# A change to a kernel

A Trainium2 kernel in Tile. Each change is traced through the code before it is run; then its result is given, and at the end why.

## The inputs

The reference program's inputs, by name, type and shape:

~~~text
x: float32 [128, 32, 512]
itok_B_78_3631: int32 [128]
L0_cond_log_dt: float32 [32]
L0_cond_C: float32 [32, 64, 2]
L0_cond_log_A_real: float32 [32, 64]
L0_cond_A_imag: float32 [32, 64]
L0_cond_D: float32 [32]
L0_ffn_gate_w: float32 [16, 512]
L0_ffn_bias: float32 [16]
L0_ffn_Wg: float32 [16, 256, 512]
L0_ffn_Wu: float32 [16, 256, 512]
L0_ffn_Wd: float32 [16, 512, 256]
L0_ffn_Sg: float32 [256, 512]
L0_ffn_Su: float32 [256, 512]
L0_ffn_Sd: float32 [512, 256]
~~~

## The kernel

This version passes the check below.

~~~python
import math
from contextlib import ExitStack
import numpy as np
import concourse.bass as bass
import concourse.tile as tile
from concourse import mybir
from concourse.masks import make_identity
from concourse._compat import with_exitstack
F32 = mybir.dt.float32
BF16 = mybir.dt.bfloat16
F16 = mybir.dt.float16
I32 = mybir.dt.int32
AF = mybir.ActivationFunctionType
ALU = mybir.AluOpType
AX = mybir.AxisListType
PSUM = bass.MemoryType.PSUM
SYNC = mybir.DependencyInfo(mybir.DependencyClass.Sync, mybir.DependencyReason.DATA)
P = 128
B, H, L, N = 128, 32, 512, 64
E, TOPK, I = 16, 4, 256
KT = L // P
IT = I // P
HB = 4
NB = H // HB
RB = 2
TB = HB * P
NC2 = H * N // P
PAD = P
YW = L + E
R = 8
SPARE = 16
ONE_HOTS = 32
AHEAD = 4
NT = (B * H * TOPK - E) // P + E
NT_MIN = B * H * TOPK // P
WSZ = 2 * KT * I + IT * L
TWO_PI = 2.0 * math.pi
C1 = 6.28125
C2 = math.floor((TWO_PI - C1) * 2.0**20) / 2.0**20
C3 = TWO_PI - C1 - C2
LN2_1 = 45426.0 / 65536.0
LN2_2 = math.log(2.0) - LN2_1
SERIES = [1.0 / math.factorial(n) for n in range(7, 0, -1)]
LA, LB = 32, 16
ROUND = 1.5 * 2.0**23
@with_exitstack
def ssm_moe_kernel(
    ctx: ExitStack,
    tc: tile.TileContext,
    x: bass.AP,
    x_t: bass.AP,
    length: bass.AP,
    log_dt: bass.AP,
    c_ri: bass.AP,
    log_a: bass.AP,
    a_imag: bass.AP,
    d_skip: bass.AP,
    gate_w: bass.AP,
    bias: bass.AP,
    w_all: bass.AP,
    out: bass.AP,
):
    nc = tc.nc
    WD = 2 * KT * I
    const = ctx.enter_context(tc.tile_pool(name="const", bufs=1))
    big = ctx.enter_context(tc.tile_pool(name="big", bufs=1))
    xp = ctx.enter_context(tc.tile_pool(name="xp", bufs=2))
    fp = ctx.enter_context(tc.tile_pool(name="fp", bufs=2))
    sp = ctx.enter_context(tc.tile_pool(name="sp", bufs=2))
    d1 = ctx.enter_context(tc.tile_pool(name="d1", bufs=1, space=bass.MemoryType.DRAM))
    ps_m = ctx.enter_context(tc.tile_pool(name="ps_m", bufs=2, space=PSUM))
    ps_g = ctx.enter_context(tc.tile_pool(name="ps_g", bufs=2, space=PSUM))
    ps_u = ctx.enter_context(tc.tile_pool(name="ps_u", bufs=2, space=PSUM))
    ps_o = ctx.enter_context(tc.tile_pool(name="ps_o", bufs=2, space=PSUM))
    conv = ctx.enter_context(ExitStack())
    ks1 = conv.enter_context(tc.tile_pool(name="ks1", bufs=1))
    yp = conv.enter_context(tc.tile_pool(name="yp", bufs=2))
    def small(name, shape, src, dtype=F32):
        t = const.tile(shape, dtype, tag=name, name=name)
        nc.sync.dma_start(out=t, in_=src)
        return t
    logs = const.tile([P, 2, NC2], F32, tag="logs", name="logs")
    for j in range(2):
        nc.sync.dma_start(
            out=logs[j * N : (j + 1) * N, 0, :], in_=log_dt[j].partition_broadcast(N)
        )
    nc.sync.dma_start(out=logs[:, 1, :], in_=log_a)
    aim = small("aim", [P, NC2], a_imag)
    cc = small("cc", [P, 2, NC2], c_ri)
    dsk = const.tile([LA, H, LB], F32, tag="dsk", name="dsk")
    nc.gpsimd.memset(dsk, 0.0)
    nc.sync.dma_start(out=dsk[LA - 1 : LA, :, LB - 1], in_=d_skip)
    len_row_i = small("len_row_i", [P, B], length.partition_broadcast(P), I32)
    len_col_i = small("len_col_i", [P, 1], length.unsqueeze(1), I32)
    bias_b = small("bias_b", [P, E], bias.partition_broadcast(P))
    gw = small("gw", [P, KT, E], gate_w)
    store = big.tile([P, 3 * WSZ + KT * H * P], F32, tag="store", name="store")
    yT = store[:, 2 * WSZ : 2 * WSZ + KT * H * P].rearrange(
        "p (n k t) -> p n k t", n=NB, k=KT
    )
    w_sh = store[:, 2 * WSZ + KT * H * P :]
    ring_flat = store[:, : R * WSZ]
    y_rows = d1.tile([B * H, YW], F32, tag="y_rows", name="y_rows")
    y_bh = y_rows.rearrange("(b h) w -> b h w", h=H)
    out_bh = out[: B * H, :].rearrange("(b h) l -> b h l", h=H)
    def load_xt(tb):
        t = xp.tile([P, KT, HB, P], F32, tag="x", name=f"xt{tb}")
        nc.sync.dma_start(out=t, in_=x_t[tb])
        return t
    def load_x(tb, name):
        t = xp.tile([P, HB, L], F32, tag="x", name=f"{name}{tb}")
        nc.sync.dma_start(out=t, in_=x[:, tb * HB : (tb + 1) * HB, :])
        return t
    ident = const.tile([P, P], F32, tag="ident", name="ident")
    make_identity(nc, ident)
    def iota(name, pattern, base, mult=0, shape=None):
        t = const.tile(shape or [P, pattern[0][1]], F32, tag=name, name=name)
        nc.gpsimd.iota(
            t,
            pattern,
            base=base,
            channel_multiplier=mult,
            allow_small_or_imprecise_dtypes=True,
        )
        return t
    lpos = iota("lpos", [[-1, L]], L - 1)
    cpos = iota("cpos", [[1, P]], 0)
    tpos = iota("tpos", [[1, NT]], 0)
    epos = iota("epos", [[1, E]], 0)
    ppos = iota("ppos", [[0, 1]], 0, 1)
    lab = const.tile([P, LA + LB], F32, tag="lab", name="lab")
    for part, n, step in ((lab[:, :LA], LA, LB), (lab[:, LA:], LB, 1)):
        nc.gpsimd.iota(
            part,
            [[-step, n]],
            base=step * (n - 1),
            channel_multiplier=0,
            allow_small_or_imprecise_dtypes=True,
        )
    half_pi = const.tile([P, 1], F32, tag="half_pi", name="half_pi")
    nc.gpsimd.memset(half_pi, math.pi / 2)
    ones = const.tile([P, P], BF16, tag="ones", name="ones")
    nc.gpsimd.memset(ones, 1.0)
    upto = const.tile([E, E], BF16, tag="upto", name="upto")
    nc.gpsimd.memset(upto, 1.0)
    nc.gpsimd.affine_select(
        out=upto,
        in_=upto,
        compare_op=ALU.is_ge,
        fill=0.0,
        base=0,
        pattern=[[1, E]],
        channel_multiplier=-1,
    )
    less = const.tile([E, P], BF16, tag="less", name="less")
    nc.gpsimd.memset(less, -float(KT - 1))
    run_on = const.tile([P, E, H], F32, tag="run_on", name="run_on")
    nc.gpsimd.memset(run_on, 1.0)
    nc.gpsimd.memset(run_on[:, :, 0:1], 0.0)
    run_e = const.tile([P, RB * HB, E], F32, tag="run_e", name="run_e")
    nc.gpsimd.memset(run_e, 1.0)
    nc.gpsimd.memset(run_e[:, :, 0:1], 0.0)
    len_col = const.tile([P, 1], F32, tag="len_col", name="len_col")
    nc.vector.tensor_copy(len_col, len_col_i)
    key_row = const.tile([P, B], F32, tag="key_row", name="key_row")
    nc.vector.tensor_copy(key_row, len_row_i)
    key_col = const.tile([P, 1], F32, tag="key_col", name="key_col")
    for key, raw, own in ((key_row, key_row, cpos), (key_col, len_col, ppos)):
        nc.vector.tensor_scalar(key, raw, 0.0, float(L), ALU.max, ALU.min)
        nc.vector.scalar_tensor_tensor(key, key, float(P), own, ALU.mult, ALU.subtract)
    longer = const.tile([P, B], BF16, tag="longer", name="longer")
    nc.vector.tensor_scalar(longer, key_row, key_col, None, ALU.is_lt)
    reach = const.tile([P, KT], BF16, tag="reach", name="reach")
    nc.vector.memset(reach, 1.0)
    for n in range(1, KT):
        nc.vector.tensor_scalar(
            reach[:, n : n + 1], len_col, float(n * P), None, ALU.is_gt
        )
    within = const.tile([P, L], F32, tag="within", name="within")
    nc.vector.tensor_scalar(within, lpos, len_col, None, ALU.is_lt)
    def ptile(name):
        return const.tile([P, NC2], F32, tag=name, name=name)
    def reduce_angle(r, k):
        nc.vector.tensor_scalar(k, r, 1.0 / TWO_PI, ROUND, ALU.mult, ALU.add)
        nc.vector.tensor_scalar(k, k, ROUND, None, ALU.subtract)
        for part in (C1, C2, C3):
            nc.vector.scalar_tensor_tensor(r, k, -part, r, ALU.mult, ALU.add)
        nc.vector.tensor_scalar(r, r, -math.pi, math.pi, ALU.max, ALU.min)
    def exp_parts(v, q, k, s):
        nc.vector.tensor_scalar(v, v, -87.0, 88.0, ALU.max, ALU.min)
        nc.vector.tensor_scalar(k, v, 1.0 / math.log(2.0), ROUND, ALU.mult, ALU.add)
        nc.vector.tensor_scalar(k, k, ROUND, None, ALU.subtract)
        for part in (LN2_1, LN2_2):
            nc.vector.scalar_tensor_tensor(v, k, -part, v, ALU.mult, ALU.add)
        nc.vector.tensor_scalar(q, v, SERIES[0], None, ALU.mult)
        for c in SERIES[1:]:
            nc.vector.scalar_tensor_tensor(q, q, c, v, ALU.add, ALU.mult)
        nc.vector.tensor_scalar(s, k, 127.0, 2.0**23, ALU.add, ALU.mult)
    def exp_into(dst, v, name):
        shape = list(v.shape)
        k, q = (ks1.tile(shape, F32, tag=f"exp_{t}", name=f"{name}_{t}") for t in "kq")
        s = ks1.tile(shape, I32, tag="exp_s", name=f"{name}_s")
        exp_parts(v, q, k, s)
        nc.vector.scalar_tensor_tensor(dst, q, 1.0, s.bitcast(F32), ALU.add, ALU.mult)
    NX = LA + LB
    CHUNKS = ((0, 2), (2, 4), (6, 4), (10, 6))
    NMAX = max(n for _, n in CHUNKS)
    WMAX = NMAX * NX
    def wide(name, w, dtype=F32, most=WMAX):
        return ks1.tile([P, most], dtype, tag=name, name=f"{name}{w}")[:, :w]
    dn = const.tile([P, 2, NC2], F32, tag="dn", name="dn")
    exp_into(dn.rearrange("p a c -> p (a c)"), logs.rearrange("p a c -> p (a c)"), "dn")
    dt, nar = dn[:, 0, :], dn[:, 1, :]
    dta_r, dta_i = ptile("dta_r"), ptile("dta_i")
    nc.vector.scalar_tensor_tensor(dta_r, nar, -1.0, dt, ALU.mult, ALU.mult)
    nc.vector.tensor_mul(dta_i, aim, dt)
    f_r = ks1.tile([P, NC2, 2, LB], F32, tag="f_r", name="f_r")
    f_i = ks1.tile([P, NC2, 2, LB], F32, tag="f_i", name="f_i")
    nc.gpsimd.memset(f_r, 0.0)
    nc.gpsimd.memset(f_i, 0.0)
    zero = const.tile([2 * NMAX, PAD], F32, tag="zero", name="zero")
    nc.gpsimd.memset(zero, 0.0)
    def waves(c0, n, lead):
        w = lead + n * NX
        v, r, k, q = (wide(t, w) for t in ("wv", "wr", "wk", "wq"))
        s, mag = wide("ws", w, I32), wide("wm", w)
        def pairs(t):
            return t[:, lead:].rearrange("p (c x) -> p c x", x=NX)
        by_l = lab.unsqueeze(1).to_broadcast([P, n, NX])
        nc.vector.tensor_mul(
            pairs(r), by_l, dta_i[:, c0 : c0 + n].unsqueeze(2).to_broadcast([P, n, NX])
        )
        nc.gpsimd.tensor_mul(
            pairs(v), by_l, dta_r[:, c0 : c0 + n].unsqueeze(2).to_broadcast([P, n, NX])
        )
        if lead:
            nc.vector.tensor_copy(r[:, :lead], dta_i)
            nc.vector.tensor_copy(v[:, :lead], dta_r)
        reduce_angle(r, k)
        nc.vector.scalar_tensor_tensor(k, r, -1.0, r, ALU.mult, ALU.max)
        nc.scalar.activation(k, k, AF.Sin, bias=half_pi, scale=-1.0)
        half = None
        if lead:
            half = ptile("half")
            nc.scalar.activation(half, r[:, :lead], AF.Sin, scale=0.5)
        nc.scalar.activation(r, r, AF.Sin)
        exp_parts(v, q, wide("we", w), s)
        s = s.bitcast(F32)
        nc.vector.scalar_tensor_tensor(mag, q, 1.0, s, ALU.add, ALU.mult)
        return tuple(pairs(t) for t in (mag, k, r)), (mag, q, s, r, half)
    first, (mag, q, s, r, half) = waves(*CHUNKS[0], NC2)
    t0, t1, t2, t3 = (ptile(f"t{i}") for i in range(4))
    ex, em1, er, ei = mag[:, :NC2], ptile("em1"), ptile("er"), ptile("ei")
    nc.vector.tensor_mul(t1, q[:, :NC2], s[:, :NC2])
    nc.vector.scalar_tensor_tensor(em1, s[:, :NC2], -1.0, t1, ALU.add, ALU.add)
    nc.vector.tensor_mul(t0, half, half)
    nc.vector.scalar_tensor_tensor(t0, t0, -2.0, ex, ALU.mult, ALU.mult)
    nc.vector.tensor_add(er, t0, em1)
    nc.vector.tensor_mul(ei, ex, r[:, :NC2])
    c_r, c_i = cc[:, 0, :], cc[:, 1, :]
    nr, ni = ptile("nr"), ptile("ni")
    nc.vector.tensor_mul(t0, c_r, er)
    nc.vector.tensor_mul(t1, c_i, ei)
    nc.vector.tensor_sub(nr, t0, t1)
    nc.vector.tensor_mul(t0, c_r, ei)
    nc.vector.tensor_mul(t1, c_i, er)
    nc.vector.tensor_add(ni, t0, t1)
    rd, m0, m1 = ptile("rd"), ptile("m0"), ptile("m1")
    nc.gpsimd.tensor_mul(m0, nar, nar)
    nc.gpsimd.tensor_mul(m1, aim, aim)
    nc.gpsimd.tensor_add(m0, m0, m1)
    nc.vector.reciprocal(rd, m0)
    nc.vector.tensor_mul(t0, ni, aim)
    nc.vector.tensor_mul(t1, nr, nar)
    nc.vector.tensor_sub(t0, t0, t1)
    nc.vector.tensor_mul(t2, ni, nar)
    nc.vector.tensor_mul(t3, nr, aim)
    nc.vector.tensor_add(t2, t2, t3)
    ct_r, ct_i = ptile("ct_r"), ptile("ct_i")
    nc.vector.scalar_tensor_tensor(ct_r, t0, 2.0, rd, ALU.mult, ALU.mult)
    nc.vector.scalar_tensor_tensor(ct_i, t2, 2.0, rd, ALU.mult, ALU.mult)
    kd_of, strip = {}, {}
    def kernels(c0, n, mag, cos, sin):
        cs = slice(c0, c0 + n)
        for j in range(2):
            rows = slice(j * N, (j + 1) * N)
            nc.vector.tensor_mul(f_r[rows, cs, j, :], cos[rows, :, LA:], mag[rows, :, LA:])
            nc.gpsimd.tensor_mul(f_i[rows, cs, j, :], sin[rows, :, LA:], mag[rows, :, LA:])
        shape = [P, n, LA]
        e_r, e_i, g_r, g_i, g_t = (
            wide(t, n * LA, most=NMAX * LA).rearrange("p (c a) -> p c a", a=LA)
            for t in ("ge_r", "ge_i", "gg_r", "gg_i", "gg_t")
        )
        nc.vector.tensor_mul(e_r, cos[:, :, :LA], mag[:, :, :LA])
        nc.gpsimd.tensor_mul(e_i, sin[:, :, :LA], mag[:, :, :LA])
        by_r = ct_r[:, cs].unsqueeze(2).to_broadcast(shape)
        by_i = ct_i[:, cs].unsqueeze(2).to_broadcast(shape)
        nc.vector.tensor_mul(g_r, e_r, by_r)
        nc.gpsimd.tensor_mul(g_t, e_i, by_i)
        nc.vector.tensor_add(g_r, g_r, g_t)
        nc.vector.tensor_mul(g_i, e_r, by_i)
        nc.gpsimd.tensor_mul(e_i, e_i, by_r)
        nc.vector.tensor_sub(g_i, g_i, e_i)
        pk = ps_o.tile([P, n, 2 * LB], F32, tag="o", name=f"pk{c0}")
        for c in range(n):
            for g, f in ((g_r, f_r), (g_i, f_i)):
                nc.tensor.matmul(
                    pk[:LA, c, :],
                    lhsT=g[:, c, :],
                    rhs=f[:, c0 + c, :, :].rearrange("p j b -> p (j b)"),
                    start=(f is f_r),
                    stop=(f is f_i),
                )
        krow = ks1.tile([LA, 2 * NMAX, LB], F32, tag="krow", name=f"krow{c0}")[:, : 2 * n, :]
        nc.vector.tensor_add(
            krow,
            pk[:LA, :, :].rearrange("a c (j b) -> a (c j) b", j=2),
            dsk[:, 2 * c0 : 2 * (c0 + n), :],
        )
        kd = d1.tile([2 * n, L + PAD], F32, tag=f"kd{c0}", name=f"kd{c0}")
        nc.sync.dma_start(out=kd[:, L:], in_=zero[: 2 * n, :])
        nc.sync.dma_start(out=kd[:, :L].rearrange("h (a b) -> a h b", a=LA), in_=krow)
        for h in range(2 * c0, 2 * (c0 + n)):
            kd_of[h] = kd[h - 2 * c0 : h - 2 * c0 + 1, :]
    def kernel_strip(tb):
        s = ks1.tile([P, HB, L], F32, tag="strip", name=f"strip{tb}", bufs=2)
        each = 1 if tb == 0 else HB
        for q in range(0, HB, each):
            kd = kd_of[tb * HB + q]
            nc.sync.dma_start(
                out=s[:, q : q + each, :],
                in_=bass.AP(kd.tensor, kd.offset, [[1, P], [PAD + L, each], [1, L]]),
            )
        strip[tb] = s
    def convolve(tb, q, xt, yb):
        h = tb * HB + q
        py = ps_g.tile([P, L], F32, tag="g", name=f"py{h}")
        for jt in range(KT):
            nc.tensor.matmul(
                py[:, : L - jt * P],
                lhsT=xt[:, jt, q, :],
                rhs=strip[tb][:, q, jt * P :],
                start=(jt == 0),
                stop=(jt == KT - 1),
            )
        nc.vector.tensor_mul(yb[:, q, :L], py, within)
        pt = ps_u.tile([P, KT, P], F32, tag="u", name=f"pt{h}")
        for kt in range(KT):
            nc.tensor.transpose(pt[:, kt, :], yb[:, q, kt * P : (kt + 1) * P], ident)
        nc.scalar.copy(yT[:, tb, :, q * P : (q + 1) * P], pt)
    sel = const.tile([P, E, H], F32, tag="sel", name="sel")
    choice = const.tile([P, H, E], F32, tag="choice", name="choice")
    pgs = {}
    def gates(tb):
        if tb % RB == 0:
            pgs[tb // RB] = ps_o.tile([P, 512], F32, tag="o", name=f"pg{tb}")
        pg = pgs[tb // RB]
        for q in range(HB):
            h = tb * HB + q
            n = h % (RB * HB)
            for lt in range(KT):
                nc.tensor.matmul(
                    pg[:, n * E : (n + 1) * E],
                    lhsT=yT[:, tb, lt, q * P : (q + 1) * P],
                    rhs=gw[:, lt, :],
                    start=(lt == 0),
                    stop=(lt == KT - 1),
                )
    def route(rb):
        nh = RB * HB
        hs = slice(rb * nh, (rb + 1) * nh)
        def stile(name, shape=(nh, E)):
            return sp.tile([P, *shape], F32, tag=name, name=f"{name}{rb}")
        def flat(t):
            return t.rearrange("p h e -> p (h e)")
        def over_e(t):
            return t.to_broadcast([P, nh, E])
        s, neg = stile("s"), stile("neg", (nh * E,))
        nc.vector.tensor_scalar(neg, pgs[rb][:, : nh * E], -1.0, None, ALU.mult)
        exp_into(neg, neg, f"sig{rb}")
        nc.vector.tensor_scalar(neg, neg, 1.0, None, ALU.add)
        nc.vector.reciprocal(flat(s), neg)
        nc.vector.tensor_add(s, s, bias_b.unsqueeze(1).to_broadcast([P, nh, E]))
        top = stile("top", (nh, 8))
        for n in range(nh):
            nc.vector.max(top[:, n, :], s[:, n, :])
        last = top[:, :, TOPK - 1 : TOPK]
        above, same, nth, free = stile("above"), stile("same"), stile("nth"), stile("free", (nh, 1))
        nc.vector.tensor_tensor(above, s, over_e(last), ALU.is_gt)
        nc.vector.tensor_tensor(same, s, over_e(last), ALU.is_equal)
        heads_run = run_e[:, :nh, :]
        nc.vector.tensor_tensor_scan(
            flat(nth), flat(heads_run), flat(same), 0.0, ALU.mult, ALU.add
        )
        nc.vector.tensor_reduce(free[:, :, 0], above, AX.X, ALU.add)
        nc.vector.tensor_scalar(free, free, -1.0, float(TOPK), ALU.mult, ALU.add)
        nc.vector.tensor_tensor(nth, nth, over_e(free), ALU.is_le)
        nc.vector.tensor_mul(same, same, nth)
        nc.vector.tensor_add(above, above, same)
        nc.vector.tensor_copy(sel[:, :, hs].rearrange("p e h -> p h e"), above)
        nc.vector.tensor_tensor_scan(
            flat(nth), flat(heads_run), flat(above), 0.0, ALU.mult, ALU.add
        )
        nc.vector.tensor_mul(choice[:, hs, :], nth, above)
        nc.vector.tensor_mul(s, s, above)
        tot = stile("tot", (nh, 1))
        nc.vector.tensor_reduce(tot[:, :, 0], s, AX.X, ALU.add)
        nc.vector.tensor_scalar(tot, tot, 1e-20, None, ALU.add)
        nc.vector.reciprocal(free, tot)
        cw = stile("cw")
        nc.vector.tensor_mul(cw, s, over_e(free))
        nc.sync.dma_start(out=y_bh[:, hs, L:], in_=cw)
    def shared(tb):
        xb = load_x(tb, "xr")
        z = fp.tile([P, IT, TB], F32, tag="z", name=f"z{tb}")
        for it in range(IT):
            pg = ps_g.tile([P, TB], F32, tag="g", name=f"g{tb}_{it}")
            pu = ps_u.tile([P, TB], F32, tag="u", name=f"u{tb}_{it}")
            for ps, w0 in ((pg, 0), (pu, I)):
                for kt in range(KT):
                    c0 = kt * 2 * I + w0 + it * P
                    nc.tensor.matmul(
                        ps,
                        lhsT=w_sh[:, c0 : c0 + P],
                        rhs=yT[:, tb, kt, :],
                        start=(kt == 0),
                        stop=(kt == KT - 1),
                    )
            sg = fp.tile([P, TB], F32, tag="sg", name=f"sg{tb}_{it}")
            nc.scalar.activation(sg, pg, AF.Silu)
            nc.vector.tensor_mul(z[:, it, :], sg, pu)
        for q in range(HB):
            po = ps_o.tile([P, L], F32, tag="o", name=f"o{tb}_{q}")
            for it in range(IT):
                c0 = WD + it * L
                nc.tensor.matmul(
                    po,
                    lhsT=z[:, it, q * P : (q + 1) * P],
                    rhs=w_sh[:, c0 : c0 + L],
                    start=(it == 0),
                    stop=(it == IT - 1),
                )
            nc.vector.tensor_add(xb[:, q, :], po, xb[:, q, :])
        return nc.sync.dma_start(out=out_bh[:, tb * HB : (tb + 1) * HB, :], in_=xb)
    def ctile(name, shape, dtype=F32):
        return cst.tile(shape, dtype, tag=name, name=name)
    def floor_div(out_, in_, by, n):
        nc.vector.tensor_scalar(
            out_, in_, 1.0 / by, -(by - 1) / (2.0 * by), ALU.mult, ALU.add
        )
        nc.vector.tensor_scalar(out_, out_, ROUND, None, ALU.add)
        nc.vector.tensor_scalar(out_, out_, ROUND, None, ALU.subtract)
    made = {}
    def slots():
        cnt = ctile("cnt", [P, E], BF16)
        cnt_f = ctile("cnt_f", [P, E])
        nc.vector.tensor_reduce(cnt_f, sel, AX.X, ALU.add)
        nc.vector.tensor_copy(cnt, cnt_f)
        yield
        pe = ps_m.tile([E, KT], F32, tag="m", name="pe")
        nc.tensor.matmul(pe, lhsT=cnt, rhs=reach, start=True, stop=True)
        many = ctile("many", [E, KT])
        nc.vector.tensor_copy(many, pe)
        nu, nu_b = ctile("nu", [E, 2]), ctile("nu_b", [E, 2], BF16)
        ntl, used = nu[:, 0:1], nu[:, 1:2]
        nc.vector.tensor_scalar(ntl, many[:, 0:1], float(P - 1), None, ALU.add)
        floor_div(ntl, ntl, P, 1)
        nc.vector.tensor_scalar(used, ntl, 0.0, None, ALU.is_gt)
        nc.vector.tensor_copy(nu_b, nu)
        pt = ps_m.tile([E, 2], F32, tag="m", name="pt_e")
        nc.tensor.matmul(pt, lhsT=upto, rhs=nu_b, start=True, stop=True)
        ends = ctile("ends", [E, 2])
        nc.vector.tensor_copy(ends, pt)
        tend, uend = ends[:, 0:1], ends[:, 1:2]
        tstart = ctile("tstart", [E, 1])
        nc.vector.tensor_sub(tstart, tend, ntl)
        first_slot = ctile("first_slot", [E, E], BF16)
        nc.vector.tensor_scalar(
            first_slot, ident[:E, :E], tstart, float(P), ALU.mult, ALU.mult
        )
        base = ps_m.tile([P, E], F32, tag="m", name="base")
        nc.tensor.matmul(base, lhsT=longer, rhs=cnt, start=True, stop=False)
        nc.tensor.matmul(base, lhsT=ones[:E, :], rhs=first_slot, start=False, stop=True)
        pos = ctile("pos", [P, E, H])
        nc.vector.tensor_tensor_scan(
            pos.rearrange("p e h -> p (e h)"),
            run_on.rearrange("p e h -> p (e h)"),
            sel.rearrange("p e h -> p (e h)"),
            0.0,
            ALU.mult,
            ALU.add,
        )
        nc.vector.tensor_sub(pos, pos, sel)
        nc.vector.tensor_add(pos, pos, base.unsqueeze(2).to_broadcast([P, E, H]))
        slot = ctile("slot", [P, TOPK, H])
        pick = ctile("pick", [P, H, E])
        for k in range(TOPK):
            nc.vector.scalar_tensor_tensor(
                pick, choice, float(k + 1), pos.rearrange("p e h -> p h e"), ALU.is_equal, ALU.mult
            )
            nc.vector.tensor_reduce(slot[:, k, :], pick, AX.X, ALU.add)
        stl, srow = ctile("stl", [P, TOPK, H]), ctile("srow", [P, TOPK, H])
        floor_div(stl, slot, P, TOPK * H)
        nc.vector.scalar_tensor_tensor(srow, stl, -float(P), slot, ALU.mult, ALU.add)
        t_e = tpos[:E, :]
        marks = ctile("marks", [E, KT + 1, NT], BF16)
        upto_n = ctile("upto_n", [E, KT - 1])
        nc.vector.tensor_scalar(
            upto_n, many[:, 1:], 1.0 / P, tstart, ALU.mult, ALU.add
        )
        nc.vector.tensor_scalar(marks[:, 0, :], t_e, tend, None, ALU.is_ge)
        nc.vector.tensor_scalar(marks[:, KT, :], t_e, tstart, None, ALU.is_lt)
        for n in range(1, KT):
            nc.vector.tensor_scalar(
                marks[:, n, :], t_e, upto_n[:, n - 1 : n], None, ALU.is_lt
            )
        used_b = ctile("used_b", [E, P], BF16)
        nc.vector.tensor_scalar(used_b, ones[:E, :], used, None, ALU.mult)
        pr = ps_m.tile([P, 3, NT], F32, tag="m", name="pr")
        nc.tensor.matmul(pr[:, 0, :], lhsT=ones[:E, :], rhs=marks[:, 0, :], start=True, stop=True)
        nc.tensor.matmul(pr[:, 1, :], lhsT=used_b, rhs=marks[:, 0, :], start=True, stop=True)
        for n in range(1, KT):
            nc.tensor.matmul(
                pr[:, 2, :], lhsT=ones[:E, :], rhs=marks[:, n, :], start=(n == 1), stop=False
            )
        nc.tensor.matmul(pr[:, 2, :], lhsT=less, rhs=marks[:, KT, :], start=False, stop=True)
        rows3 = ctile("rows3", [P, 3, NT])
        nc.scalar.copy(rows3, pr)
        num = rows3[:, 1, :]
        ntk = ctile("ntk", [P, NT], I32)
        nc.vector.tensor_scalar(ntk, rows3[:, 2, :], 1.0, None, ALU.add)
        texp = ctile("texp", [P, NT])
        nc.vector.tensor_scalar(texp, rows3[:, 0, :], float(E - 1), None, ALU.min)
        nc.vector.tensor_scalar(
            marks[:, 1, :], num[:E, :], float(R - 1), uend, ALU.add, ALU.is_ge
        )
        nc.vector.tensor_scalar(marks[:, 2, : R - 1], t_e[:, : R - 1], uend, None, ALU.is_ge)
        pl = ps_m.tile([P, 2, NT], F32, tag="m", name="pl")
        nc.tensor.matmul(pl[:, 0, :], lhsT=ones[:E, :], rhs=marks[:, 1, :], start=True, stop=True)
        nc.tensor.matmul(
            pl[:, 1, : R - 1], lhsT=ones[:E, :], rhs=marks[:, 2, : R - 1], start=True, stop=True
        )
        lexp, lexp0 = ctile("lexp", [1, NT], I32), ctile("lexp0", [1, R - 1], I32)
        nc.vector.tensor_scalar(lexp, pl[:1, 0, :], float(E - 1), None, ALU.min)
        nc.vector.tensor_scalar(lexp0, pl[:1, 1, : R - 1], float(E - 1), None, ALU.min)
        def trow(name, dtype=F32):
            return ctile(name, [1, NT], dtype)
        def mod_r(dst, src, add):
            nc.vector.tensor_scalar(
                dst, src, 1.0 / R, add / R - (R - 1) / (2.0 * R), ALU.mult, ALU.add
            )
            nc.vector.tensor_scalar(dst, dst, ROUND, None, ALU.add)
            nc.vector.tensor_scalar(dst, dst, ROUND, -float(R), ALU.subtract, ALU.mult)
            nc.vector.scalar_tensor_tensor(dst, src, float(add), dst, ALU.add, ALU.add)
        place, first = trow("place"), trow("first")
        woff, loff, load = trow("woff", I32), trow("loff", I32), trow("load", I32)
        mod_r(place, num[:1, :], 0)
        nc.vector.tensor_scalar(woff, place, float(WSZ), None, ALU.mult)
        mod_r(place, num[:1, :], R - 1)
        nc.vector.tensor_scalar(loff, place, float(WSZ), None, ALU.mult)
        nc.vector.memset(first, 1.0)
        nc.vector.tensor_tensor(first[:, 1:], num[:1, 1:], num[:1, : NT - 1], ALU.is_gt)
        nc.vector.scalar_tensor_tensor(
            load, pl[:1, 0, :], float(E), first, ALU.is_lt, ALU.mult
        )
        fresh = trow("fresh", I32)
        nc.vector.tensor_copy(fresh, first)
        full = trow("full", I32)
        nc.vector.tensor_scalar(full, rows3[:1, 0, :], float(E), None, ALU.is_lt)
        made.update(
            texp=texp, woff=woff, load=load, loff=loff, lexp=lexp, lexp0=lexp0, ntk=ntk, fresh=fresh, full=full
        )
        yield
        HALF = B * H // 2
        tok = ctile("tok", [P, H])
        nc.gpsimd.iota(
            tok,
            [[1, H]],
            base=-HALF,
            channel_multiplier=H,
            allow_small_or_imprecise_dtypes=True,
        )
        nc.vector.scalar_tensor_tensor(tok, tok, 0.0, tok, ALU.is_ge, ALU.add)
        cpos_h, tpos_h = ctile("cpos_h", [P, P], F16), ctile("tpos_h", [P, NT], F16)
        nc.vector.tensor_copy(cpos_h, cpos)
        nc.vector.tensor_copy(tpos_h, tpos)
        pa = ps_m.tile([P, NT], F32, tag="m", name="pa")
        n = 0
        for h in range(H):
            for k in range(TOPK):
                rows = sp.tile([P, P], F16, tag="rows", name=f"rows{h}_{k}", bufs=4)
                cols = sp.tile([P, NT], F16, tag="cols", name=f"cols{h}_{k}", bufs=4)
                nc.vector.tensor_scalar(
                    rows, cpos_h, srow[:, k, h : h + 1], None, ALU.is_equal
                )
                nc.vector.tensor_scalar(
                    cols,
                    tpos_h,
                    stl[:, k, h : h + 1],
                    tok[:, h : h + 1],
                    ALU.is_equal,
                    ALU.mult,
                )
                nc.tensor.matmul(
                    pa, lhsT=rows, rhs=cols, start=(n == 0), stop=(n == H * TOPK - 1)
                )
                n += 1
                if n % ONE_HOTS == 0 and n < H * TOPK:
                    yield
        empty, row, late = ctile("empty", [P, NT]), ctile("row", [P, NT]), ctile("late", [P, NT])
        get, put = ctile("get", [P, NT], I32), ctile("put", [P, NT], I32)
        nc.vector.tensor_scalar(empty, pa, 0.0, None, ALU.is_equal)
        nc.vector.tensor_scalar(late, pa, 0.0, None, ALU.is_gt)
        nc.vector.scalar_tensor_tensor(row, pa, float(HALF), late, ALU.add, ALU.subtract)
        nc.vector.tensor_copy(get, row)
        spare = ctile("spare", [P, SPARE, SPARE])
        nc.gpsimd.iota(
            spare,
            [[0, SPARE], [P, SPARE]],
            base=B * H - HALF,
            channel_multiplier=1,
            allow_small_or_imprecise_dtypes=True,
        )
        nc.vector.tensor_mul(empty, empty, spare.rearrange("p a b -> p (a b)")[:, :NT])
        nc.vector.tensor_add(put, empty, row)
        made.update(get=get, put=put)
        yield
    kernels(*CHUNKS[0], *first)
    kernel_strip(0)
    xb = load_xt(0)
    nc.sync.dma_start(out=w_sh, in_=w_all[E])
    later = list(CHUNKS[1:])
    for tb in range(NB):
        yb = yp.tile([P, HB, L], F32, tag="yb", name=f"yb{tb}")
        x_next = load_xt(tb + 1) if tb + 1 < NB else None
        for q in range(HB):
            convolve(tb, q, xb, yb)
        nc.sync.dma_start(out=y_bh[:, tb * HB : (tb + 1) * HB, :L], in_=yb)
        if later:
            c0, n = later.pop(0)
            kernels(c0, n, *waves(c0, n, 0)[0])
        if tb + 1 < NB:
            kernel_strip(tb + 1)
        gates(tb)
        if tb % RB == RB - 1:
            route(tb // RB)
        xb = x_next
    conv.close()
    cst = ctx.enter_context(tc.tile_pool(name="cst", bufs=1))
    gp = ctx.enter_context(tc.tile_pool(name="gp", bufs=2))
    def dep(of, on, why):
        tc.add_manual_dep(of.ins, on.ins.name, SYNC, reason=why)
    def load_expert(e, dst, cond=None):
        return nc.sync.dma_start(
            out=dst, in_=w_all[bass.ds(e, 1)].rearrange("o p w -> p (o w)"), cond=cond
        )
    def homes(pool, tag, shape, n):
        return [pool.tile(shape, F32, tag=tag, name=f"{tag}_{i}", bufs=n) for i in range(n)]
    def at(tiles, t):
        return tiles[t % len(tiles)]
    yg = homes(gp, "yg", [P, YW], AHEAD + 2)
    def gather(t):
        nc.gpsimd.indirect_dma_start(
            out=at(yg, t),
            out_offset=None,
            in_=y_rows[:, :],
            in_offset=bass.IndirectOffsetOnAxis(ap=made["get"][:, t : t + 1], axis=0),
        )
    def free_after(j):
        last = (max(j - 1, 0) * WSZ - 1) // (KT * TB)
        return min(last, NB - 1)
    adds, making = [], slots()
    loads = []
    gathered = 0
    next(making)
    for tb in range(NB):
        adds.append(shared(tb))
        next(making, None)
        while "get" in made and gathered < AHEAD:
            gather(gathered)
            gathered += 1
        while "lexp0" in made and len(loads) < R - 1 and free_after(len(loads)) <= tb:
            j = len(loads)
            e = nc.sync.value_load(made["lexp0"][0:1, j : j + 1], min_val=0, max_val=E - 1)
            loads.append(load_expert(e, ring_flat[:, j * WSZ : (j + 1) * WSZ]))
    put, texp, woff, load, loff, lexp, ntk, fresh, full = (
        made[t] for t in "put texp woff load loff lexp ntk fresh full".split()
    )
    w0s, k_ts = {}, {}
    yt = homes(gp, "yt", [P, KT, P], 2)
    wts = homes(gp, "wt", [P, 1], 4)
    junks = homes(gp, "junk", [P, E], 2)
    sgs = homes(gp, "sgt", [P, I], 2)
    zs = homes(gp, "zt", [P, I], 2)
    zts = homes(gp, "zT", [P, IT, P], 2)
    obs = homes(gp, "ob", [P, L], 3)
    p_t, p_gu = homes(ps_m, "m", [P, KT, P], 2), homes(ps_g, "g", [P, 2 * I], 2)
    p_z, p_o = homes(ps_u, "u", [P, IT, P], 2), homes(ps_o, "o", [P, L], 2)
    marks = {}
    def tokens(t):
        pt = at(p_t, t)
        for kt in range(KT):
            nc.tensor.transpose(pt[:, kt, :], at(yg, t)[:, kt * P : (kt + 1) * P], ident)
        nc.scalar.copy(at(yt, t), pt)
        nc.vector.scalar_tensor_tensor(
            at(junks, t),
            epos,
            texp[:, t : t + 1],
            at(yg, t)[:, L:],
            ALU.is_equal,
            ALU.mult,
            accum_out=at(wts, t),
        )
    def in_ring(t, mm):
        for other in loads[t + 1 :]:
            tc.declare_no_dep(mm.ins, other.ins, reason="another place of the ring")
        dep(mm, loads[t], "the tile's expert")
    def registers(t):
        w0s[t] = nc.tensor.value_load(
            woff[0:1, t : t + 1], min_val=0, max_val=(R - 1) * WSZ
        )
        k_ts[t] = nc.tensor.value_load(ntk[0:1, t : t + 1], min_val=1, max_val=KT)
    def inner(t):
        pgu = at(p_gu, t)
        k_t = k_ts[t]
        def products(n):
            for q in range(KT - n, KT):
                mm = nc.tensor.matmul(
                    pgu,
                    lhsT=at(yt, t)[:, q, :],
                    rhs=ring_flat[:, bass.ds(w0s[t] + q * 2 * I, 2 * I)],
                    start=(q == KT - n),
                    stop=(q == KT - 1),
                )
                in_ring(t, mm)
        with tc.If(k_t > 2) as many:
            with tc.If(k_t > 3) as all4:
                products(4)
            with all4.Else():
                products(3)
        with many.Else():
            with tc.If(k_t > 1) as two:
                products(2)
            with two.Else():
                products(1)
        sg = at(sgs, t)
        nc.scalar.activation(sg, pgu[:, :I], AF.Silu)
        nc.vector.scalar_tensor_tensor(
            at(zs, t), pgu[:, I:], at(wts, t), sg, ALU.mult, ALU.mult
        )
    def turn(t):
        for it in range(IT):
            nc.tensor.transpose(
                at(p_z, t)[:, it, :], at(zs, t)[:, it * P : (it + 1) * P], ident
            )
        nc.vector.tensor_copy(at(zts, t), at(p_z, t))
    def outer(t):
        po = at(p_o, t)
        for it in range(IT):
            mm = nc.tensor.matmul(
                po,
                lhsT=at(zts, t)[:, it, :],
                rhs=ring_flat[:, bass.ds(w0s[t] + WD + it * L, L)],
                start=(it == 0),
                stop=(it == IT - 1),
            )
            in_ring(t, mm)
        ob = at(obs, t)
        nc.vector.tensor_copy(ob, po)
        add = nc.gpsimd.indirect_dma_start(
            out=out,
            out_offset=bass.IndirectOffsetOnAxis(ap=put[:, t : t + 1], axis=0),
            in_=ob,
            in_offset=None,
            compute_op=ALU.add,
        )
        dep(add, marks[t], "the rows it adds to")
        for other in adds:
            tc.declare_no_dep(add.ins, other.ins, reason="other rows, or behind the mark")
        adds.append(add)
    def order(t):
        new = nc.sync.value_load(fresh[0:1, t : t + 1], min_val=0, max_val=1)
        with tc.If(new > 0):
            wait = nc.sync.nop()
            for other in adds:
                dep(wait, other, "the rows they add to")
        marks[t] = nc.sync.nop()
    with tc.manual_schedule(engines=None):
        def turn_of(step):
            if step + AHEAD < NT:
                gather(step + AHEAD)
            else:
                nc.gpsimd.nop()
            if step >= 2:
                order(step - 2)
                turn(step - 2)
            if step < NT:
                tokens(step)
            if 1 <= step <= NT:
                inner(step - 1)
            if step >= 2:
                outer(step - 2)
            if step < NT:
                registers(step)
            if 1 <= step < NT:
                t = step - 1
                e = nc.sync.value_load(lexp[0:1, t : t + 1], min_val=0, max_val=E - 1)
                to = nc.sync.value_load(loff[0:1, t : t + 1], min_val=0, max_val=(R - 1) * WSZ)
                go = nc.sync.value_load(load[0:1, t : t + 1], min_val=0, max_val=1)
                ld = load_expert(e, ring_flat[:, bass.ds(to, WSZ)], go)
                for other in loads:
                    tc.declare_no_dep(ld.ins, other.ins, reason="another place of the ring")
                loads.append(ld)
        for step in range(NT_MIN + 2):
            turn_of(step)
        def rest(step):
            if step == NT + 2:
                return
            _, (some,) = nc.values_load_multi_w_load_instructions(
                full[0:1, step - 2 : step - 1], min_val=0, max_val=1
            )
            with tc.If(some > 0):
                turn_of(step)
                rest(step + 1)
        rest(NT_MIN + 2)
def _laid_out(inputs):
    a = {k: np.asarray(v) for k, v in inputs.items()}
    wg, wu, wd = (
        np.concatenate([a[f"L0_ffn_W{k}"], a[f"L0_ffn_S{k}"][None]], axis=0) for k in "gud"
    )
    rows = E + 1
    wg, wu = (
        w[..., ::-1].reshape(rows, I, KT, P).transpose(0, 3, 2, 1) for w in (wg, wu)
    )
    wgu = np.concatenate([wg, wu], axis=3).reshape(rows, P, KT * 2 * I)
    wd = wd.reshape(rows, L, IT, P).transpose(0, 3, 2, 1).reshape(rows, P, IT * L)
    laid = {
        "x": a["x"],
        "x_t": a["x"].reshape(B, NB, HB, KT, P).transpose(1, 4, 3, 2, 0),
        "length": a["itok_B_78_3631"],
        "log_dt": a["L0_cond_log_dt"].reshape(NC2, 2).T,
        "c_ri": a["L0_cond_C"].reshape(NC2, P, 2).transpose(1, 2, 0),
        "log_a": a["L0_cond_log_A_real"].reshape(NC2, P).T,
        "a_imag": a["L0_cond_A_imag"].reshape(NC2, P).T,
        "d_skip": a["L0_cond_D"].reshape(1, H),
        "gate_w": a["L0_ffn_gate_w"][:, ::-1].reshape(E, KT, P).transpose(2, 1, 0),
        "bias": a["L0_ffn_bias"],
        "w_all": np.concatenate([wgu, wd], axis=2),
    }
    return {k: np.ascontiguousarray(v) for k, v in laid.items()}
def kernel(**inputs):
    import concourse.bacc as bacc
    from concourse.bass_utils import run_bass_kernel_spmd
    nc = bacc.Bacc("TRN2", target_bir_lowering=False, num_devices=1)
    arrays, args = {}, []
    for name, a in _laid_out(inputs).items():
        arrays[f"in_{name}"] = a
        args.append(
            nc.dram_tensor(
                f"in_{name}", a.shape, mybir.dt.from_np(a.dtype), kind="ExternalInput"
            ).ap()
        )
    args.append(nc.dram_tensor("out_0", (B * H + SPARE * P, L), F32, kind="ExternalOutput").ap())
    with tile.TileContext(nc) as tc:
        ssm_moe_kernel(tc, *args)
    r = run_bass_kernel_spmd(nc, [arrays], core_ids=[0])
    return np.asarray(r.results[0]["out_0"])[: B * H].reshape(B, H, L)
~~~

## The check

Each version is built for the chip and then run in the instruction-level simulator with its race detector on. The run must end, and the outputs must be finite and agree with the reference within bounds. A version can fail by a data race, a semaphore race, a deadlock, NaN or inf, wrong values, a read of memory that it has not written, or a refusal by the build. The simulator fills memory that was never written with NaN and refuses most reads of bytes that still belong to an earlier tile. Tile gives a tile its slot at its first write; tiles of one tag take their slots in the order in which the code first writes them, while other ready work may be reordered; a deadlock over slots is found when the kernel is built.

## Change 1, to the kernel above

~~~diff
--- before.py
+++ after.py
@@ -160,24 +160,6 @@
     run_e = const.tile([P, RB * HB, E], F32, tag="run_e", name="run_e")
     nc.gpsimd.memset(run_e, 1.0)
     nc.gpsimd.memset(run_e[:, :, 0:1], 0.0)
-    len_col = const.tile([P, 1], F32, tag="len_col", name="len_col")
-    nc.vector.tensor_copy(len_col, len_col_i)
-    key_row = const.tile([P, B], F32, tag="key_row", name="key_row")
-    nc.vector.tensor_copy(key_row, len_row_i)
-    key_col = const.tile([P, 1], F32, tag="key_col", name="key_col")
-    for key, raw, own in ((key_row, key_row, cpos), (key_col, len_col, ppos)):
-        nc.vector.tensor_scalar(key, raw, 0.0, float(L), ALU.max, ALU.min)
-        nc.vector.scalar_tensor_tensor(key, key, float(P), own, ALU.mult, ALU.subtract)
-    longer = const.tile([P, B], BF16, tag="longer", name="longer")
-    nc.vector.tensor_scalar(longer, key_row, key_col, None, ALU.is_lt)
-    reach = const.tile([P, KT], BF16, tag="reach", name="reach")
-    nc.vector.memset(reach, 1.0)
-    for n in range(1, KT):
-        nc.vector.tensor_scalar(
-            reach[:, n : n + 1], len_col, float(n * P), None, ALU.is_gt
-        )
-    within = const.tile([P, L], F32, tag="within", name="within")
-    nc.vector.tensor_scalar(within, lpos, len_col, None, ALU.is_lt)
     def ptile(name):
         return const.tile([P, NC2], F32, tag=name, name=name)
     def reduce_angle(r, k):
@@ -332,6 +314,26 @@
                 in_=bass.AP(kd.tensor, kd.offset, [[1, P], [PAD + L, each], [1, L]]),
             )
         strip[tb] = s
+    kernels(*CHUNKS[0], *first)
+    kernel_strip(0)
+    len_col = const.tile([P, 1], F32, tag="len_col", name="len_col")
+    nc.vector.tensor_copy(len_col, len_col_i)
+    key_row = const.tile([P, B], F32, tag="key_row", name="key_row")
+    nc.vector.tensor_copy(key_row, len_row_i)
+    key_col = const.tile([P, 1], F32, tag="key_col", name="key_col")
+    for key, raw, own in ((key_row, key_row, cpos), (key_col, len_col, ppos)):
+        nc.vector.tensor_scalar(key, raw, 0.0, float(L), ALU.max, ALU.min)
+        nc.vector.scalar_tensor_tensor(key, key, float(P), own, ALU.mult, ALU.subtract)
+    longer = const.tile([P, B], BF16, tag="longer", name="longer")
+    nc.vector.tensor_scalar(longer, key_row, key_col, None, ALU.is_lt)
+    reach = const.tile([P, KT], BF16, tag="reach", name="reach")
+    nc.vector.memset(reach, 1.0)
+    for n in range(1, KT):
+        nc.vector.tensor_scalar(
+            reach[:, n : n + 1], len_col, float(n * P), None, ALU.is_gt
+        )
+    within = const.tile([P, L], F32, tag="within", name="within")
+    nc.vector.tensor_scalar(within, lpos, len_col, None, ALU.is_lt)
     def convolve(tb, q, xt, yb):
         h = tb * HB + q
         py = ps_g.tile([P, L], F32, tag="g", name=f"py{h}")
@@ -625,22 +627,20 @@
         nc.vector.tensor_add(put, empty, row)
         made.update(get=get, put=put)
         yield
-    kernels(*CHUNKS[0], *first)
-    kernel_strip(0)
     xb = load_xt(0)
     nc.sync.dma_start(out=w_sh, in_=w_all[E])
-    later = list(CHUNKS[1:])
+    chunk_at = {0: CHUNKS[1], 2: CHUNKS[2], HB + 1: CHUNKS[3]}
     for tb in range(NB):
         yb = yp.tile([P, HB, L], F32, tag="yb", name=f"yb{tb}")
         x_next = load_xt(tb + 1) if tb + 1 < NB else None
         for q in range(HB):
             convolve(tb, q, xb, yb)
-        nc.sync.dma_start(out=y_bh[:, tb * HB : (tb + 1) * HB, :L], in_=yb)
-        if later:
-            c0, n = later.pop(0)
-            kernels(c0, n, *waves(c0, n, 0)[0])
-        if tb + 1 < NB:
-            kernel_strip(tb + 1)
+            if tb * HB + q in chunk_at:
+                c0, n = chunk_at[tb * HB + q]
+                kernels(c0, n, *waves(c0, n, 0)[0])
+            if q == 0 and tb + 1 < NB:
+                kernel_strip(tb + 1)
+        nc.scalar.dma_start(out=y_bh[:, tb * HB : (tb + 1) * HB, :L], in_=yb)
         gates(tb)
         if tb % RB == RB - 1:
             route(tb // RB)
@@ -697,10 +697,26 @@
     p_t, p_gu = homes(ps_m, "m", [P, KT, P], 2), homes(ps_g, "g", [P, 2 * I], 2)
     p_z, p_o = homes(ps_u, "u", [P, IT, P], 2), homes(ps_o, "o", [P, L], 2)
     marks = {}
+    def by_tiles(k_t, some):
+        with tc.If(k_t > 2) as many:
+            with tc.If(k_t > 3) as all4:
+                some(4)
+            with all4.Else():
+                some(3)
+        with many.Else():
+            with tc.If(k_t > 1) as two:
+                some(2)
+            with two.Else():
+                some(1)
     def tokens(t):
         pt = at(p_t, t)
-        for kt in range(KT):
-            nc.tensor.transpose(pt[:, kt, :], at(yg, t)[:, kt * P : (kt + 1) * P], ident)
+        def transposes(n):
+            for q in range(KT - n, KT):
+                nc.tensor.transpose(pt[:, q, :], at(yg, t)[:, q * P : (q + 1) * P], ident)
+        if t < len(p_t):
+            transposes(KT)
+        else:
+            by_tiles(k_ts[t], transposes)
         nc.scalar.copy(at(yt, t), pt)
         nc.vector.scalar_tensor_tensor(
             at(junks, t),
@@ -722,7 +738,6 @@
         k_ts[t] = nc.tensor.value_load(ntk[0:1, t : t + 1], min_val=1, max_val=KT)
     def inner(t):
         pgu = at(p_gu, t)
-        k_t = k_ts[t]
         def products(n):
             for q in range(KT - n, KT):
                 mm = nc.tensor.matmul(
@@ -733,16 +748,7 @@
                     stop=(q == KT - 1),
                 )
                 in_ring(t, mm)
-        with tc.If(k_t > 2) as many:
-            with tc.If(k_t > 3) as all4:
-                products(4)
-            with all4.Else():
-                products(3)
-        with many.Else():
-            with tc.If(k_t > 1) as two:
-                products(2)
-            with two.Else():
-                products(1)
+        by_tiles(k_ts[t], products)
         sg = at(sgs, t)
         nc.scalar.activation(sg, pgu[:, :I], AF.Silu)
         nc.vector.scalar_tensor_tensor(
@@ -786,6 +792,7 @@
                 dep(wait, other, "the rows they add to")
         marks[t] = nc.sync.nop()
     with tc.manual_schedule(engines=None):
+        registers(0)
         def turn_of(step):
             if step + AHEAD < NT:
                 gather(step + AHEAD)
@@ -800,8 +807,8 @@
                 inner(step - 1)
             if step >= 2:
                 outer(step - 2)
-            if step < NT:
-                registers(step)
+            if step + 1 < NT:
+                registers(step + 1)
             if 1 <= step < NT:
                 t = step - 1
                 e = nc.sync.value_load(lexp[0:1, t : t + 1], min_val=0, max_val=E - 1)
~~~

### Trace

**Step 1. Hunks.**
- H1 and H2: the block making `len_col`, `key_row`, `key_col`, `longer`, `reach` and `within` (pool `const`) moves below `kernel_strip`. `kernels(*CHUNKS[0], *first)` and `kernel_strip(0)` move up in front of it.
- H3: chunks 1 to 3 are built after heads 0, 2 and `HB + 1` = 5. `kernel_strip(tb + 1)` runs at `q == 0`. The `yb` store moves to the scalar queue. This touches `kd_of`, tags `strip` (bufs 2), `krow`, the `wide` tags and PSUM tag `o` (`pk`, `pg`).
- H4: `by_tiles` is factored out. `tokens` transposes only the last `k_ts[t]` blocks of `pt` (pool `ps_m`, tag `m`, two homes) for t ≥ 2, while the copy into `yt` stays whole.
- H5 and H6: `inner` calls `by_tiles`.
- H7 and H8: `registers(0)` runs before the loop, and `registers(step + 1)` replaces `registers(step)`.

**Step 2. Moved constants.** Are their inputs written earlier and their readers traced later? `len_col_i`, `len_row_i`, `cpos`, `ppos` and `lpos` are made at the top. `within` is first read in `convolve`, and `longer` and `reach` in `slots`; both are called later. `kernels` and `kernel_strip` read none of them. `kernels` needs `ct_r`, `ct_i`, `f_r`, `f_i`, `dsk` and `zero`, all written above the new call.

The loop rebinds the names `key`, `raw`, `own` and `n`. `waves`, `kernels`, `gates`, `route` and `slots` each bind their own `n`, so nothing is captured wrongly.

**Step 3. Does `kd_of` hold each head in time?** Chunk (c0, n) gives heads 2c0 to 2(c0+n)−1, so the chunks give 0–3, 4–11, 12–19 and 20–31.
- h=0: chunk 1 is built, then strip 1 (heads 4–7). The `if ... in chunk_at` comes before the strip call.
- h=2: chunk 2 is built.
- h=4 (tb=1, q=0): strip 2 needs 8–11, from chunk 1.
- h=5: chunk 3 is built.
- h=8: strip 3 needs 12–15. h=12: strip 4 needs 16–19. h=16 to 24: strips 5–7 need 20–31.

Every key exists when it is asked for. Each four-row read at pitch `PAD + L` stays inside one `kd`: rows 0–3 and 4–7 of the 8-row tiles, and rows 0–3, 4–7 and 8–11 of the 12-row tile.

**Step 4. Slots of `strip`.** There are two buffers. Strip tb+1 takes the slot of strip tb−1, whose last reader is `convolve(tb-1, 3)`, traced earlier. Strip tb stays live in the other slot for q = 1..3. The wait points backwards only.

**Step 5. PSUM tag `o`, two slots.** The first writes come in the order pk0, pk2 (h=0), pk6 (h=2), pg0 (`gates(0)`), pk10 (h=5), pg2.
- pk6 waits on the `krow` add of pk0, and pg0 on the add of pk2.
- pg0 lives until `route(0)` after tb=1. pk10 takes the slot of pk6, released by its add.
- pg2 takes the first slot that frees, and both releases are traced earlier.

At most one long-lived `pg` and one `pk` are open, so no cycle forms. `krow` and the `wide` tags have one buffer each. The next chunk's writes wait on readers that belong wholly to the earlier chunk, which ends with the `kd` DMA. `first` is consumed by the first `kernels` call before `waves` reuses those tags.

**Step 6. `nc.scalar.dma_start` for `yb`.** This is a plain fp32 SBUF-to-DRAM copy with no cast. The Trainium skill's "DMA: Bandwidth & Descriptors" states that a DMA issued from ACT is a hardware-generated one like SP's, and that completion is known only from the semaphore, not from a shared queue.

The store writes columns `:L` of `y_rows`, while `route` writes `L:`, which is disjoint. The reader is `gather`, through `in_=y_rows[:, :]` on a pool tile, so Tile's wait on the store's completion orders it whichever queue issues it. On ScalarE the neighbours are the `yT` copies. The store waits on VectorE's four `tensor_mul` into `yb`, which do not need any later ScalarE instruction.

**Step 7. Registers.** `tokens(step)` needs `k_ts[step]` for step ≥ 2, and it is loaded at the end of step−1.
- Step 0 uses `registers(0)` and loads register set 1.
- Step 1 runs `inner(0)` and loads set 2. Step 2 runs `tokens(2)`, `inner(1)` and `outer(0)`.
- NT = (16384−16)//128 + 16 = 143 and NT_MIN = 128. Step 141 loads set 142, and step 142 loads none because 143 < 143 is false. Step 144 runs `outer(142)`.
- In `rest`, set step+1 is loaded inside `If(some > 0)`, and its users are in `rest(step + 1)`, which is nested within that `If`.

About three `w0s` and two `k_ts` values are live at a time, one more of each than before. The Trainium skill does not say how many registers there are, but the growth is two values.

`tokens`' new branch holds TensorE transposes only, and `k_ts` is a TensorE value. The ScalarE copy stands after the `If`.

**Step 8. Does `nc.scalar.copy(at(yt, t), pt)` read unwritten PSUM?** The homes are two tiles made once, each [128, 4, 128] fp32, which is 2 KiB and one bank. `if t < len(p_t): transposes(KT)` writes all four blocks of home 0 at t=0 and of home 1 at t=1, under those tiles' own names. These writes are unconditional at steps 0 and 1.

For t ≥ 2 with k=1, only block 3 is rewritten. Blocks 0–2 hold an earlier token tile's transposed rows, which are finite and belong to the same tile object. No other tile takes the `m` slots after `slots` has ended. The gathered rows of `y_rows` are all written, so the contents are not NaN.

**Step 9. Are the stale blocks used?** `products(n)` reads `at(yt, t)[:, q, :]` for q in `range(KT - n, KT)`, with the same `k_ts[t]` and the same branch tree. That is exactly the range `transposes(n)` wrote. For k=3, blocks 1–3 are written and blocks 1–3 are multiplied. For k=4, all four are. The weight pick reads `yg[:, L:]` directly, so it does not depend on `pt`.

**Step 10. Accumulation bits and ordering on `pt`.** The Trainium skill's "PSUM — Partial Sum Buffer" states that a first matmul clears the bits of its bank and leaves the data. Each transpose is a single write that overwrites its block, so untouched blocks remain readable. The same page warns that two engines on one bank collide.

The transposes of t+2 write the bank that ScalarE read at t. Tile tracks that write-after-read on the home tile, and it schedules an `If` block as a unit. The ScalarE copy at t+2 is traced after the block and reads what it writes. TensorE's order in a turn is `turn`, `tokens`, `inner`, `outer`, `registers`. The branch waits on `gather(step)`, issued four steps earlier, and on the copy from two steps earlier, so both waits point backwards.

**Step 11. Weighing.** No certain fault appeared. The keys, slots and registers of steps 3–7 resolve in order. The riskiest new access is the whole-tile copy out of a partly rewritten `pt`. It is closed by `if t < len(p_t): transposes(KT)` and by `products` using the same range. What remains possible is a builder limit on registers, or on dependencies across the added branches. The forecast is a pass.

Verdict before the run: it passes the check (chance of passing: 80 in 100).

### Result

The version passed the check.

## Why change 1 passed

A near version read memory that it had not written, or went out of bounds:

~~~text
RuntimeError: Attempt to read data for psum tensor m_1_2518 (id: 144) accessed memory that's potentially conflicting with
  - pa_1508 (line 589, id: 94)
~~~

From that version to this one:

~~~diff
--- before.py
+++ after.py
@@ -714,5 +714,8 @@
             for q in range(KT - n, KT):
                 nc.tensor.transpose(pt[:, q, :], at(yg, t)[:, q * P : (q + 1) * P], ident)
-        by_tiles(k_ts[t], transposes)
+        if t < len(p_t):
+            transposes(KT)
+        else:
+            by_tiles(k_ts[t], transposes)
         nc.scalar.copy(at(yt, t), pt)
         nc.vector.scalar_tensor_tensor(
~~~

The weakest place is `nc.scalar.copy(at(yt, t), pt)`. It reads all four blocks of a home of tag `m`, while `by_tiles(k_ts[t], transposes)` writes only blocks `KT - n` to `KT - 1`. The two homes take the `ps_m` slots that `slots` used before them; `pa` was the last tile made there.

The message shows the deciding rule: most reads of bytes that still belong to an earlier tile are refused, this copy's among them. `if t < len(p_t): transposes(KT)` writes each home whole at t=0 and t=1, so every byte belongs to that home before its first copy. Later partial writes leave finite rows of an earlier token tile, and `products` reads only `range(KT - n, KT)` under the same `k_ts[t]`.

The near version lacks this branch. Its message names `m_1_2518`, home 1, against `pa_1508`. The first use of home 1 is t=1, and the ScalarE copy is its only reader. A whole write there would have given every byte to home 1, so `ntk` there was below 4, and the copy met blocks that still belonged to `pa`. Before the change, the unconditional loop over `kt` in `tokens` protected the same copy.

On a chip the near version would likely copy stale words that no matmul reads, since the Trainium skill's "PSUM — Partial Sum Buffer" states that unwritten bytes keep their old data and stay readable (not run).

The trace in hindsight. The forecast was right. Step 8 decided it: it named the whole-tile copy out of `pt` as the risk and closed it with `if t < len(p_t): transposes(KT)`, the branch whose absence fails the near version. Step 9 confirmed that `products` uses the same range. One statement in step 7 is false: step 0 does not use the values of `registers(0)`, since `tokens(0)` takes `transposes(KT)`; their first user is `inner(0)` at step 1. It does not affect the verdict.

Step 7 rested on a guess about the number of registers, and step 10 on the builder tracking dependencies across the added branches. The pass settles both for the build and the simulator. It also settles step 8's unchecked claim that the gathered rows of `y_rows` are all written, for these inputs.

To carry over. When a change makes the writes into a reused tile conditional or partial while a later copy still reads the tile whole, check that each home is written whole under its own name before its first read. Also check that the real consumers read only the range just written.
